# Two graph-attention layers followed by causal attention and mixture-of-experts

A Trainium2 kernel in Tile, and a series of changes to it. Each change is traced through the code, then its result is given.

The kernel counts edges between 625 nodes with PE matmuls of one-hot and step tiles into the PSUM tile `cps`, interleaved with the first layer's projection. `prepare` builds the pairs of a group on the Vector and Scalar engines, `tally` loads the group's tile number on PE and multiplies the pairs, and `decode` unpacks each row tile of `cps` into three column fields of `C`. `Messages` then uses `C` as mask and weight of the graph attention, and a causal attention, a router and expert matmuls follow. `tc.manual_schedule` holds PE, Vector and Scalar to the written order in the counting part, and Tile's dependencies and tag slots order the engines against each other.

## The inputs

The reference program's inputs, by name, type and shape:

~~~text
x: float32 [625, 768]
src: int32 [20000]
dst: int32 [20000]
L0_gnn_W1: float32 [768, 1024]
L0_gnn_a_src1: float32 [4, 256]
L0_gnn_a_dst1: float32 [4, 256]
L0_gnn_b1: float32 [1024]
L0_gnn_g1: float32 [1024]
L0_gnn_be1: float32 [1024]
L0_gnn_Wr1: float32 [768, 1024]
L0_gnn_br1: float32 [1024]
L0_gnn_W2: float32 [1024, 768]
L0_gnn_a_src2: float32 [1, 768]
L0_gnn_a_dst2: float32 [1, 768]
L0_gnn_b2: float32 [768]
L0_gnn_g2: float32 [768]
L0_gnn_be2: float32 [768]
L0_gnn_Wr2: float32 [1024, 768]
L0_gnn_br2: float32 [768]
L0_ffn_ln1_g: float32 [768]
L0_ffn_ln1_b: float32 [768]
L0_ffn_ln2_g: float32 [768]
L0_ffn_ln2_b: float32 [768]
L0_ffn_Wq: float32 [12, 768, 64]
L0_ffn_Wk: float32 [12, 768, 64]
L0_ffn_Wv: float32 [12, 768, 64]
L0_ffn_Wp: float32 [768, 768]
L0_ffn_bp: float32 [768]
L0_ffn_Wg: float32 [768, 8]
L0_ffn_W1: float32 [8, 768, 3072]
L0_ffn_b1: float32 [8, 3072]
L0_ffn_W2: float32 [8, 3072, 768]
L0_ffn_b2: float32 [8, 768]
~~~

## The kernel

This version passes the check below. Parts that the changes do not touch are left out, as marked.

~~~python
from contextlib import ExitStack, nullcontext
import concourse.bass as bass
import concourse.tile as tile
from concourse import mybir
from concourse.bass import ds
from concourse.masks import make_identity
from concourse._compat import with_exitstack
F32 = mybir.dt.float32
F16 = mybir.dt.float16
BF16 = mybir.dt.bfloat16
I32 = mybir.dt.int32
U32 = mybir.dt.uint32
AF = mybir.ActivationFunctionType
OP = mybir.AluOpType
AX = mybir.AxisListType
PSUM = bass.MemoryType.PSUM
DRAM = bass.MemoryType.DRAM
N = 625
R = 125
T = N // R
XR = 120
D = 768
KD = D // 128
HC = 1024
KH = HC // 128
HEADS, HID = 4, 256
NE = 20000
EJ = NE // R
GJ = 4
G = EJ // GJ
GE = R * GJ
MAXIN = 126
SH = -(-N // 3)
FIELD = 256.0
SH2 = (N + 1) // 2
FIELD2 = 4096.0
PART = 16
ROUND = 12582912.0
H, HS = 12, 64
E, DF = 8, 3072
B = 128
NS = E + N // B
AHEAD = 24
WARM = 20
SHUFFLE = (0, 3, 2, 4, 1, 5, 6, 7)
Q = 32
U = B // Q + 1
TA = 3
RE = 640
NR = E * RE + 2 * B
FC = 1024
NFC = DF // FC
NK = DF // 128
BH = E * NK // 2
BLK = FC // 128
NEG = -1.0e30
EPS = 1e-5
ORDER = mybir.DependencyInfo(mybir.DependencyClass.Sync, mybir.DependencyReason.DATA)
def row_bcast(v, n):
    return bass.AP(tensor=v.tensor, offset=v.offset, ap=[[0, B], [1, n]])
@with_exitstack
def gnn_moe_kernel(ctx: ExitStack, tc: tile.TileContext, p, out):
    nc = tc.nc
    const = ctx.enter_context(tc.tile_pool(name="const", bufs=1))
    keep = ctx.enter_context(tc.tile_pool(name="keep", bufs=1))
    small = ctx.enter_context(tc.tile_pool(name="small", bufs=4))
    dram = ctx.enter_context(tc.tile_pool(name="dram", bufs=1, space=DRAM))
    early = ctx.enter_context(ExitStack())
    wp = early.enter_context(tc.tile_pool(name="wp", bufs=4))
    xg = dram.tile([NR, D], F32, name="xg")
    xr = dram.tile([NR, D + 1], F32, name="xr")
    xid_all = keep.tile([128, T, D + 1], F32, name="xid")
    xid = xid_all[:R]
    x = xid[:, :, :D]
    bT_all = keep.tile([128, E * NK], F32, name="bT_all")
    nc.gpsimd.iota(xid.bitcast(I32)[:, :, D:D + 1].rearrange("p t o -> p (t o)"),
                   pattern=[[R, T]], base=0, channel_multiplier=1)
    def wload(name, k, n, src):
        w = wp.tile([128, 3072], F32, tag="w", name=name)
        v = w[:, :k * n].rearrange("p (k n) -> p k n", k=k)
        nc.sync.dma_start(v, src)
        return v
    def halves(name, w, k, n):
        r = k // 2 * 128
        return [wload(f"{name}{i}", k // 2, n,
                      w[i * r:(i + 1) * r, :].rearrange("(k p) n -> p k n", p=128))
                for i in range(2)]
    def part(w, k, c, i, n):
        return w[c * 2 // k][:, c % (k // 2), i * n:(i + 1) * n]
    ident = const.tile([128, 128], F32, name="ident")
    make_identity(nc, ident)
    eps = const.tile([128, 1], F32, name="eps")
    nc.vector.memset(eps, EPS)
    eps2 = const.tile([128, 1], F32, name="eps2")
    nc.vector.memset(eps2, EPS * EPS)
    nc.scalar.activation(small.tile([R, 1], F32, name="sd"), eps[:R], AF.Sqrt)
    before32 = const.tile([R, R], F32, name="before32")
# ... lines 98 to 100 left out
    before = const.tile([R, R], BF16, name="before")
    nc.vector.tensor_copy(before, before32)
    ones = const.tile([R, R], BF16, name="ones")
    nc.vector.memset(ones, 1.0)
    idr = ident[:R, :R]
    def norm_stats(a, n):
        st = small.tile([R, 2, 6], F32, name="st")
        for i in range(2):
            nc.vector.bn_stats(st[:, i, :], a[:, i * (n // 2):(i + 1) * (n // 2)])
        mv = small.tile([R, 2], F32, name="mv")
        nc.vector.bn_aggr(mv, st.rearrange("p a b -> p (a b)"))
        sd = small.tile([R, 1], F32, name="sd")
        nc.scalar.activation(sd, mv[:, 1:2], AF.Sqrt, bias=eps[:R])
        rs = small.tile([R, 1], F32, name="rstd")
        nc.vector.reciprocal(rs, sd)
        return mv[:, 0:1], rs
    def norm_affine(o, a, n, g, b):
        mu, rs = norm_stats(a, n)
        nc.vector.scalar_tensor_tensor(o, a, mu, g, op0=OP.subtract, op1=OP.mult)
        nc.vector.scalar_tensor_tensor(o, o, rs, b, op0=OP.mult, op1=OP.add)
    def load_vector(b, v):
        nc.gpsimd.dma_start(b, row_bcast(v, D))
        return b[:R]
    def cols(t):
        return slice(t * R, (t + 1) * R)
    with tc.tile_pool(name="gnn", bufs=1) as gp:
        C = gp.tile([R, T, N], F32, name="C")
        yT = gp.tile([128, T * D], F32, tag="yT", name="yT")[:, :KD * N]
        yT = yT.rearrange("p (k n) -> p k n", k=KD)
        xl = gp.tile([R, T, HC], F32, tag="xl", name="xl1")
        rows = gp.tile([R, HEADS, N], F32, tag="rows", name="rows1")
        al = gp.tile([R, 2, T, HEADS], F32, tag="al", name="al1")
        def load_bc(tag, v, n, eng=nc.gpsimd):
            b = gp.tile([B, D if tag == "bc4" else HC], F32, tag=tag, name=tag)
            eng.dma_start(b[:, :n], row_bcast(v, n))
            return b[:R, :n]
        def residual(t):
            pr = gp.tile([R, HC], F32, name="pr", bufs=3)
            def half(i, pp):
                for c in range(KD):
                    nc.tensor.matmul(pp[:R, :], yT[:, c, cols(t)], part(wr1, KD, c, i, 512),
                                     start=(c == 0), stop=(c == KD - 1))
                return pr[:, i * 512:(i + 1) * 512]
            return pr, half
        def raised(rows, al, t, h):
            z = gp.tile([R, N], F32, name="z", bufs=4)
            nc.scalar.activation(z, rows[:, h, :], AF.Identity, bias=al[:, 1, t, h:h + 1])
            return z
        def leaky(z):
            nc.vector.scalar_tensor_tensor(z, z, 0.2, z, op0=OP.mult, op1=OP.max)
            return z
        def lifted(rows, al, t, h):
            return leaky(raised(rows, al, t, h))
        with tc.tile_pool(name="oneh", bufs=12) as op_, \
                tc.tile_pool(name="cps", bufs=1, space=PSUM) as cps_, \
                tc.tile_pool(name="pps", bufs=3, space=PSUM) as pps:
            bb = []
            flat = op_.tile([2 * G, GE + MAXIN], F32, name="flat", bufs=1)
            for i, (n, eng) in enumerate((("dst", nc.sync), ("src", nc.scalar))):
                eng.dma_start(flat.bitcast(I32)[i * G:(i + 1) * G, :GE],
                              p[n].rearrange("(g e) -> g e", e=GE))
            def xload(eng, t):
                eng.dma_start(x[:XR, t, :], p["x"][t * R:t * R + XR, :])
# ... lines 164 to 178 left out
            for i in range(2):
                bb.append(op_.tile([BH, 128], F32, name=f"bb{i}", bufs=1))
                nc.sync.dma_start(bb[i], p["L0_ffn_b1"].rearrange("e (k p) -> (e k) p", p=128)
                                  [i * BH:(i + 1) * BH, :])
            def etile(shape, name, dtype=F32):
                return op_.tile([R] + shape, dtype, name=name, bufs=1)
# ... lines 185 to 192 left out
            nc.vector.memset(zeros, 0.0)
            unround = etile([1], "unround")
            nc.vector.memset(unround, -ROUND)
            cps = cps_.tile([R, T, 512], F32, name="cps")
            counting = ExitStack()
            ah = counting.enter_context(tc.tile_pool(name="ahead", bufs=AHEAD))
            engines = {mybir.EngineType[n] for n in ("PE", "DVE", "Activation")}
            ordered = ExitStack()
            ordered.enter_context(tc.manual_schedule(engines=engines))
            def clear(n):
                for t in range(T):
                    nc.tensor.matmul(cps[:, t, :n], zeros[:, :R], zeros[:, :n], start=True,
                                     stop=False, skip_group_check=True)
            def step(n, at, on_act):
                o = ah.tile([R, n], F16, name=f"step{n}", bufs=2 if n > R + SH else None)
# ... lines 208 to 212 left out
            def target(n, at, weight):
                o = ah.tile([R, n], F16, name=f"oh{n}", bufs=2 if n > R else None)
                nc.vector.tensor_scalar(o, iota[:, :n], at, weight, op0=OP.is_equal, op1=OP.mult)
                return o
            def pair(s, w, d, on_act):
                return target(R, d, w), step(SH + 1, s, on_act)
            def count(where, pair):
                nc.tensor.matmul(where, *pair, start=False, stop=False, skip_group_check=True)
            def places(src, weight, past):
# ... lines 222 to 239 left out
            pt = pps.tile([128, 512], F32, tag="p1", name="pt")
# ... lines 241 to 244 left out
            pt0 = pps.tile([128, 512], F32, tag="p1", name="pt0")
# ... lines 246 to 256 left out
            def deviation(t):
                st = small.tile([R, 2, 6], F32, name="st")
                for i in range(2):
                    nc.vector.bn_stats(st[:, i, :], x[:, t, i * (D // 2):(i + 1) * (D // 2)])
                mv = small.tile([R, 2], F32, name="mv")
                nc.vector.bn_aggr(mv, st.rearrange("p a b -> p (a b)"))
                sd = small.tile([R, 1], F32, name="sd")
                nc.scalar.activation(sd, mv[:, 1:2], AF.Sqrt, bias=eps[:R])
                return mv, sd
            def normalized(t, mv, sd):
                rs = small.tile([R, 1], F32, name="rstd")
                nc.vector.reciprocal(rs, sd)
                y = op_.tile([R, D], F32, name="y", bufs=2)
                nc.vector.tensor_scalar(y, x[:, t, :], mv[:, 0:1], rs, op0=OP.subtract, op1=OP.mult)
                return y
# ... lines 272 to 276 left out
            tli = op_.tile([1, G], I32, name="tli", bufs=1)
# ... lines 278 to 295 left out
            def overlaps():
                below = etile([T - 1, G], "below")
                nc.vector.tensor_tensor(below, tl[:, None, :].to_broadcast([R, T - 1, G]),
                                        tile_no[:, :, None].to_broadcast([R, T - 1, G]), op=OP.is_lt)
                cnt = etile([T - 1], "cntg")
                nc.vector.tensor_reduce(cnt, below, AX.X, OP.add)
                cnti = op_.tile([1, T - 1], I32, name="cnti", bufs=1)
                nc.vector.tensor_copy(cnti, cnt[0:1, :])
                for i in range(3):
                    rest.append(etile([T - 1, GJ], f"rest{i}"))
                for t in range(1, T):
                    last = nc.values_load(cnti[0:1, t - 1:t], engines=[mybir.EngineType.Pool],
                                          min_val=0, max_val=G)
                    for r, a in zip(rest, (padded["past"], padded["upper"], edges)):
                        nc.gpsimd.tensor_copy(r[:, t - 1, :],
                                              a[:, ds(last, 1), :].rearrange("p o j -> p (o j)"))
                    nc.gpsimd.tensor_scalar_add(rest[2][:, t - 1, :], rest[2][:, t - 1, :],
                                                -float(t * R))
            oki = op_.tile([1, 1], I32, name="oki", bufs=1)
            def examine():
                nc.vector.tensor_copy(flat[:G, GE:], ahead)
                bad = op_.tile([G, 2], F32, name="bad", bufs=1)
                for i, (d, op) in enumerate(((1, OP.is_gt), (MAXIN, OP.is_equal))):
                    m = op_.tile([G, GE], F32, name="wrong", bufs=1)
                    nc.vector.scalar_tensor_tensor(m, flat[:G, :GE], 1.0, flat[:G, d:d + GE],
                                                   op0=OP.mult, op1=op, accum_out=bad[:, i:i + 1])
                    yield
                one32 = op_.tile([G, 1], F32, name="one32", bufs=1)
                nc.vector.memset(one32, 1.0)
                ptot = pps.tile([128, 512], F32, tag="p1", name="ptot")
                for i in range(2):
                    nc.tensor.matmul(ptot[:1, 0:1], one32, bad[:, i:i + 1], start=(i == 0),
                                     stop=(i == 1))
                nc.vector.tensor_scalar(oki, ptot[:1, 0:1], 0.0, None, op0=OP.is_equal)
            def turn_y(y, t):
                def copies():
                    for k, tp in tps:
                        nc.scalar.copy(yT[:, k:k + 3, cols(t)], tp[:, :3, :R])
                tps = []
                for k in range(0, KD, 3):
                    tp = pps.tile([128, 4, 128], F32, tag="p1", name="tpy")
                    for i in range(3):
                        nc.tensor.transpose(tp[:, i, :R], y[:, (k + i) * 128:(k + i + 1) * 128], idr)
                    tps.append((k, tp))
                return copies
            def project1(t, i, pp=None, c0=0, c1=KD):
                if pp is None:
                    pp = pps.tile([128, 512], F32, tag="p1", name="pp1")
                for c in range(c0, c1):
                    nc.tensor.matmul(pp[:R, :], yT[:, c, cols(t)], part(w1, KD, c, i, 512),
                                     start=(c == 0), stop=(c == KD - 1))
                if c1 < KD:
                    return pp
                return lambda: nc.scalar.copy(xl[:, t, i * 512:(i + 1) * 512], pp[:R, :])
            def residual1(i):
                pp = pps.tile([128, 512], F32, tag="p1", name="ppr")
                o = res[0][1](i, pp)
                return lambda: nc.scalar.copy(o, pp[:R, :])
            def dots(t):
                for h in range(HEADS):
                    c = slice(h * HID, (h + 1) * HID)
                    for k, b in enumerate((bs, bd)):
                        junk = op_.tile([R, HID], F32, name="junk", bufs=2)
                        nc.vector.scalar_tensor_tensor(
                            junk, xl[:, t, c], 1.0, b[:, c], op0=OP.mult, op1=OP.mult,
                            accum_out=al[:, k, t, h:h + 1])
            def spread(t):
                tp = pps.tile([128, 4, 128], F32, tag="p1", name="tpa1")
                for h in range(HEADS):
                    nc.tensor.transpose(tp[:R, h, :R], al[:, 0, t, h:h + 1].to_broadcast([R, R]), idr)
                if t < T - 1:
                    nc.scalar.copy(rows[:, :, cols(t)], tp[:R, :, :R])
                return lambda: nc.scalar.copy(rows[:, :, cols(t)], tp[:R, :, :R])
            res = {0: residual(0)}
            def expert_biases():
                tb = pps.tile([128, 512], F32, tag="p1", name="tb")
                for i in range(2):
                    nc.tensor.transpose(tb[:, i * BH:(i + 1) * BH], bb[i], ident[:BH, :BH])
                nc.scalar.copy(bT_all, tb[:, :2 * BH])
            groups = iter(range(G))
            waiting = []
            def prepare(n):
                for g in [g for _, g in zip(range(n), groups)]:
                    waiting.append((g, [pair(*(a[:, g, j:j + 1] for a in (past, upper, drel)),
                                             j < GJ - 1 or g > 4 and g % 2 == 1)
                                        for j in range(GJ)]))
            def tally(held=None):
                def tile_of(g):
                    return nc.values_load(tli[0:1, g:g + 1], engines=[mybir.EngineType.PE],
                                          min_val=0, max_val=T - 1)
                if held is not None:
                    held = [tile_of(g) for g, _ in waiting]
                    yield
                while waiting:
                    g, pairs = waiting.pop(0)
                    at = held.pop(0) if held else tile_of(g)
                    where = cps[:, ds(at, 1), :SH + 1].rearrange("p o n -> p (o n)")
                    for pr_ in pairs:
                        count(where, pr_)
            def some(n):
                prepare(n)
                for _ in tally():
                    pass
            turned = turn_y(y, 0)
            turned()
            check = examine()
            part_sums = [project1(0, i, None, 0, KD // 2) for i in range(2)]
            some(3)
            overlaps()
            copied = [project1(0, i, pp, KD // 2) for i, pp in enumerate(part_sums)]
            some(2)
            y = normalized(1, *deviation(1))
            prepare(3)
            tallied = tally([])
            next(tallied)
            turned = turn_y(y, 1)
            for c in (*copied, turned):
                c()
            for _ in tallied:
                pass
            for t in range(1, T):
                copied = project1(t, 0)
                some(3)
                copied()
                dots(t - 1)
                if t + 1 < T:
                    dev = deviation(t + 1)
                copied = project1(t, 1)
                some(2)
                if t + 1 < T:
                    turned = turn_y(normalized(t + 1, *dev), t + 1)
                    some(3)
                    turned()
                copied()
                spread(t - 1)
                next(check, None)
                if t == 1:
                    expert_biases()
            copied = residual1(0)
            dots(T - 1)
            some(3)
            border = []
            for t in range(1, T):
                for j in range(GJ):
                    border.append((t, pair(*(r[:, t - 1, j:j + 1] for r in rest),
                                           j < (GJ - 1 if t < T - 2 else GJ // 2))))
                if t == T - 3:
                    copied()
            for t, b in border[:8]:
                count(cps[:, t, :SH + 1], b)
            rows_made = spread(T - 1)
            for t, b in border[8:]:
                count(cps[:, t, :SH + 1], b)
            copied = residual1(1)
            for _ in check:
                pass
            counting.close()
            ah = counting.enter_context(tc.tile_pool(name="decode", bufs=T))
            def decode(t):
                s = ah.tile([R, SH + 1], F32, name="s")
                nc.scalar.copy(s, cps[:, t, :SH + 1])
                yield
                d = ah.tile([R, SH], F32, name="d")
                nc.vector.tensor_tensor(d, s[:, :SH], s[:, 1:], op=OP.subtract)
                yield
                for k, unit in ((2, FIELD * FIELD), (1, FIELD)):
                    n = min(SH, N - k * SH)
                    field = C[:, t, k * SH:k * SH + n]
                    nc.vector.tensor_scalar(s[:, :n], d[:, :n], 1.0 / unit, ROUND, op0=OP.mult,
                                            op1=OP.add)
                    yield
                    nc.scalar.activation(field, s[:, :n], AF.Identity, bias=unround)
                    yield
                    low = C[:, t, :SH] if k == 1 else d
                    nc.vector.scalar_tensor_tensor(low[:, :n], field, -unit, d[:, :n],
                                                   op0=OP.mult, op1=OP.add)
                    yield
            def decode2(t):
                d = ah.tile([R, SH2], F32, name="d2", bufs=2)
                nc.scalar.copy(d, cps[:, t, 1:SH2 + 1])
                nc.vector.tensor_tensor(d, cps[:, t, :SH2], d, op=OP.subtract)
                hi = ah.tile([R, SH2], F32, name="hi2", bufs=2)
                nc.vector.tensor_scalar(hi, d, 1.0 / FIELD2, ROUND, op0=OP.mult, op1=OP.add)
                nc.scalar.activation(hi, hi, AF.Identity, bias=unround)
                nc.vector.scalar_tensor_tensor(d, hi, -FIELD2, d, op0=OP.mult, op1=OP.add)
                nc.vector.tensor_add(C[:, t, :SH2], C[:, t, :SH2], d)
                nc.vector.tensor_add(C[:, t, SH2:], C[:, t, SH2:], hi[:, :N - SH2])
            going = [decode(t) for t in range(T)]
            for d in going:
                next(d)
            rows_made()
            def twice():
                for t in range(T + 1):
                    if t < T:
                        next(going[t])
                    if t:
                        next(going[t - 1])
            twice()
            for d in going:
                next(d)
            twice()
            for t, d in enumerate(going):
                if t == T - 1:
                    copied()
                next(d)
            for d in going:
                next(d)
            zs = [raised(rows, al, 0, h) for h in range(HEADS)]
            nc.scalar.activation(small.tile([R, 1], F32, name="sd"), eps[:R], AF.Exp)
            ok = nc.values_load(oki[0:1, 0:1], min_val=0, max_val=1)
            with tc.If(ok == 0):
                nc.vector.tensor_scalar(upper, src, float(SH2), None, op0=OP.is_ge)
# ... lines 508 to 529 left out
            ordered.close()
            counting.close()
        right = ctx.enter_context(ExitStack())
        sx = right.enter_context(tc.tile_pool(name="sx", bufs=1, side="right", reuse_waits="tile"))
        l1g = load_vector(sx.tile([B, D], F32, tag="xa", name="l1g"), p["L0_ffn_ln1_g"])
        l1b = load_vector(sx.tile([B, D + 1], F32, tag="ra", name="l1b")[:, :D], p["L0_ffn_ln1_b"])
        norms = keep.tile([R, T, 4], F32, name="norms")
        with tc.tile_pool(name="gw", bufs=2, reuse_waits="tile") as gw, \
                tc.tile_pool(name="gps", bufs=2, space=PSUM, reuse_waits="tile") as ps, \
                tc.tile_pool(name="hps", bufs=2, space=PSUM, reuse_waits="tile") as hps:
            def psum_half():
                return hps.tile([128, 512], F32, name="ph")
            def turn(dst, src, k, t):
                tp = ps.tile([128, 8, 128], F32, tag="p2", name="tp")
                for i in range(k):
                    nc.tensor.transpose(tp[:, i, :R], src[:, i * 128:(i + 1) * 128], idr)
                nc.scalar.copy(dst[:, :, cols(t)], tp[:, :k, :R])
            class Messages:
                def __init__(self, t, heads):
                    self.t, self.heads = t, heads
                    self.neg = gw.tile([R, N], F32, name="neg", bufs=1)
                    nc.vector.tensor_scalar(self.neg, C[:, t, :], 0.0, NEG, op0=OP.is_equal,
                                            op1=OP.mult)
                    self.tot = small.tile([R, HEADS], F32, name="tot")
                    self.z, self.zT, self.agg = {}, {}, None
                def peak(self, h, z):
                    m = small.tile([R, 2], F32, name="m")
                    nc.vector.tensor_tensor_reduce(z, z, self.neg, scale=1.0, scalar=-3.0e38,
                                                   op0=OP.add, op1=OP.max, accum_out=m[:, 0:1])
                    nc.vector.tensor_scalar_mul(m[:, 1:2], m[:, 0:1], -1.0)
                    nc.scalar.activation(z, z, AF.Exp, bias=m[:, 1:2])
                def mass(self, h, z):
                    self.weighed = nc.vector.scalar_tensor_tensor(
                        z, z, 1.0, C[:, self.t, :], op0=OP.mult, op1=OP.mult,
                        accum_out=self.tot[:, h:h + 1])
                    self.z[h] = z
                def weigh(self, h, rows, al):
                    z = lifted(rows, al, self.t, h)
                    self.peak(h, z)
                    self.mass(h, z)
                def turn(self, h):
                    tp = ps.tile([128, 8, 128], F32, tag="p2", name="tpz")
                    z = self.z.pop(h)
                    for s in range(T):
                        nc.tensor.transpose(tp[:R, s, :R], z[:, cols(s)], idr)
                    self.zT[h] = gw.tile([R, T, R], F32, name="zT")
                    nc.scalar.copy(self.zT[h], tp[:R, :T, :R])
                def gather(self, h, pieces, xl, tag="acc"):
                    if self.agg is None:
                        self.agg = ps.tile([128, 8, 128] if tag == "p2" else [128, 1024], F32,
                                           tag=tag, name="agg", bufs=1 if tag == "acc" else 2)
                        if tag == "p2":
                            self.agg = self.agg.rearrange("p a b -> p (a b)")
                    zT = self.zT.pop(h)
                    for c0, x0, n in pieces:
                        for s in range(T):
                            nc.tensor.matmul(self.agg[:R, c0:c0 + n], zT[:, s, :],
                                             xl[:, s, x0:x0 + n], start=(s == 0), stop=(s == T - 1))
                def inverse(self):
                    inv = small.tile([R, HEADS], F32, name="inv")
# ... lines 590 to 594 left out
            first_tile = ExitStack()
            first_tile.enter_context(tc.manual_schedule(engines=engines))
            w2 = halves("w2", p["L0_gnn_W2"], KH, D)
            br1 = load_bc("bc1", p["L0_gnn_br1"], HC)
            be1 = load_bc("bc0", p["L0_gnn_be1"], HC)
            h1T = gw.tile([128, KH, N], F32, name="h1T", bufs=1)
            msgs = {0: Messages(0, HEADS)}
            for h in range(HEADS + 1):
                if h < HEADS:
                    msgs[0].peak(h, leaky(zs[h]))
                if h:
                    msgs[0].mass(h - 1, zs[h - 1])
            def project_residual(t):
                res[t] = residual(t)
                for i in range(2):
                    ph = psum_half()
                    o = res[t][1](i, ph)
                    nc.vector.tensor_add(o, ph[:R, :], br1[:, i * 512:(i + 1) * 512])
            def messages(t, between=None):
                this, then = msgs[t], None
                if t + 1 < T:
                    then = msgs[t + 1] = Messages(t + 1, HEADS)
                for h in range(HEADS):
                    this.turn(h)
                    if then:
                        then.weigh(h, rows, al)
                    if h:
                        this.gather(h - 1, [((h - 1) * HID, (h - 1) * HID, HID)], xl)
                if between is not None:
                    turn(h1T, between, KH, t - 1)
                h = HEADS - 1
                this.gather(h, [(h * HID, h * HID, HID)], xl)
                inv = this.inverse()
                hw = gw.tile([R, HC], F32, tag="hw", name="hw1")
                for h in range(HEADS):
                    c = slice(h * HID, (h + 1) * HID)
                    nc.vector.scalar_tensor_tensor(hw[:, c], this.agg[:R, c], inv[:, h:h + 1],
                                                   b1[:, c], op0=OP.mult, op1=OP.add)
                norm_affine(hw, hw, HC, g1, be1)
                nc.vector.scalar_tensor_tensor(hw, hw, 0.0, res.pop(t)[0], op0=OP.max, op1=OP.add)
                return hw
            def project(t):
# ... lines 637 to 642 left out
                for s, b in enumerate((as2, ad2)):
                    junk = gw.tile([R, HC], F32, tag="hw", name="junk")
# ... lines 645 to 658 left out
            xl2 = gp.tile([128, T * D], F32, tag="yT", name="xl2")[:R]
            xl2 = xl2.rearrange("p (t d) -> p t d", t=T)
            al2 = gp.tile([R, 2, T, HEADS], F32, name="al2")
# ... lines 662 to 666 left out
            nc.scalar.activation(small.tile([R, 1], F32, name="sd"), eps[:R], AF.Exp)
# ... lines 668 to 682 left out
            rows2 = gp.tile([R, HEADS, N], F32, tag="rows", name="rows2")
            tp = ps.tile([128, 8, 128], F32, tag="p2", name="tpa")
# ... lines 685 to 687 left out
            def weigh2(t):
                msgs[t] = Messages(t, 1)
                msgs[t].weigh(0, rows2, al2)
            def finish2(t):
                m = msgs.pop(t)
                inv = m.inverse()
                hw = gw.tile([R, HC], F32, tag="hw", name="hw2")
# ... lines 695 to 723 left out
    pos = [keep.tile([R, 1], I32, name=f"pos{t}") for t in range(T)]
    nblk = keep.tile([1, 1], I32, name="nblk")
    table = keep.tile([1, 2, NS + 1], I32, name="table")
    first = keep.tile([1, 1], I32, name="first")
    sxt = right.enter_context(tc.tile_pool(name="sxt", bufs=1, side="right", reuse_waits="tile"))
    xaT = sxt.tile([128, KD, B], F32, name="xaT")
    pool, SP, PE = mybir.EngineType.Pool, mybir.EngineType.SP, mybir.EngineType.PE
    rt = ctx.enter_context(ExitStack())
    ap = rt.enter_context(tc.tile_pool(name="rt", bufs=1, side="right", reuse_waits="tile"))
    with tc.tile_pool(name="att", bufs=1, reuse_waits="tile") as a1, \
            tc.tile_pool(name="aw", bufs=3, reuse_waits="tile") as aw, \
            tc.tile_pool(name="aps", bufs=2, space=PSUM, reuse_waits="tile") as ps:
        bp, l2g, l2b = (load_vector(ap.tile([B, D], F32, tag=n, name=n), p["L0_ffn_" + m])
                        for n, m in (("bp", "bp"), ("l2g", "ln2_g"), ("l2b", "ln2_b")))
        wg = ap.tile([128, KD, E], F32, name="wg")
        nc.gpsimd.dma_start(wg, p["L0_ffn_Wg"].rearrange("(k p) e -> p k e", p=128))
        zt = ap.tile([B, D + 1], F32, tag="zt", name="zt")
        nc.vector.memset(zt[:, :D], 0.0)
        nc.gpsimd.iota(zt.bitcast(I32)[:, D:D + 1], pattern=[[0, 1]], base=N, channel_multiplier=0)
        def head_weights(name, w, which=(0, 1)):
            got = []
            for i in which:
                t_ = wp.tile([128, 3072], F32, tag="w", name=f"{name}{i}")
# ... lines 747 to 753 left out
        def turn(dst, src, k, t):
            for a in range(0, k, 3):
                tp = ps.tile([128, 512], F32, tag="tp", name="tp")
# ... lines 757 to 761 left out
        xx = ap.tile([R, T, D], F32, name="xx")
        hT = ap.tile([128, KD, N], F32, tag="xT", name="hT")
        def normed(t):
            nc.vector.tensor_scalar(xx[:, t, :], x[:, t, :], norms[:, t, 0:1], norms[:, t, 2:3],
                                    op0=OP.subtract, op1=OP.mult)
            nc.vector.tensor_add(xx[:, t, :], xx[:, t, :], bp)
        def first_norm(t):
            st = small.tile([R, 2, 6], F32, name="st1")
# ... lines 770 to 776 left out
            hw = aw.tile([R, D], F32, tag="eT0" if t % 2 else "e", name="h", bufs=1)
# ... lines 778 to 785 left out
        xa = sx.tile([B, D], F32, tag="xa", name="xa")
        ra = sx.tile([B, D + 1], F32, tag="ra", name="ra")
        later = a1.tile([R, N], F32, name="later")
# ... lines 789 to 791 left out
        v = a1.tile([R, T, D], F32, name="v")
        w = head_weights("L0_ffn_Wv", p["L0_ffn_Wv"])
        for t in range(T):
            for i in range(2):
                pp = ps.tile([128, 512], F32, tag="p1", name="pv")
# ... lines 797 to 809 left out
        for i in range(2):
            wpj.append(a1.tile([128, KD, 384], F32, name=f"wpj{i}"))
# ... lines 812 to 814 left out
        for buf, w in ((xg, D), (xr, D + 1)):
            v_ = buf.rearrange("(p b) d -> p b d", b=nb)
            for b in range(0, nb, 8):
                n = min(8, nb - b)
                s = nc.sync.dma_start(v_[:, b:b + n, :], zt[:, None, :w].to_broadcast([B, n, w]))
                tc.add_manual_dep(s.ins, v_done.ins.name, ORDER)
        h2 = ap.tile([R, T, D], F32, tag="xT", name="h2")
        lg = ap.tile([R, T, E], F32, name="lg")
        aT = a1.tile([128, KD, N], F32, tag="aT", name="aT")
        qk = {}
        def queries_keys(j):
            i, c0 = j // 3, (j % 3) * 128
            qk[j] = [aw.tile([128, N], F32, name=n, bufs=2) for n in ("qT", "kT")]
            for dst, w, scale in ((qk[j][0], wq[i], D ** -0.5), (qk[j][1], wk[i], 1.0)):
                for a, b in ((0, SH2), (SH2, N)):
                    pp = ps.tile([128, 512], F32, tag="p1", name="pq")
# ... lines 831 to 845 left out
        def weigh(j, part, apart=False):
            at, bank = places(part), places(part, 512)
            qT, kT = qk[j]
            sc = [ps.tile([128, 1024], F32, tag="sc", name="sc")[:R] for h in range(2)]
# ... lines 850 to 857 left out
            e = aw.tile([R, 2, 8 * R], F32, tag="e", name="e", bufs=1)
            of = aw.tile([R, 3, T, 2], F32, name="of")
# ... lines 860 to 879 left out
        def turn_probs(j, part, tag, both=False):
            e, at = weights.pop((j, part)), places(part)
            blocks = [(t, h, u) for t in part for h in range(2) for u in range(t + 1)]
            eT = aw.tile([128, len(blocks), R], F32, tag=f"eT{tag}", name="eT", bufs=1)[:R]
            for k in range(0, len(blocks), 4):
                tp = ps.tile([128, 512], F32, tag="p1" if both and k >= 8 else "tp", name="tpe")
# ... lines 886 to 894 left out
        def mix(j, tiles, tag="p1"):
            for some in tiles:
                o = ps.tile([128, 512], F32, tag=tag, name="o")
# ... lines 898 to 907 left out
        def tile_turned(src, dst):
            for k in range(0, KD, 3):
                tp = ps.tile([128, 512], F32, tag="tp", name="tp")
# ... lines 911 to 915 left out
        def turn_rows(dst, src, ps, part, copy):
            k0, k1 = ((0, 4), (4, KD))[part]
            tp = ps.tile([128, 512], F32, tag="tp", name="tpx").rearrange("p (k r) -> p k r", k=4)
# ... lines 919 to 923 left out
        def project(t, i, cs):
            if cs[0] == 0:
                po[t, i] = ps.tile([128, 512], F32, tag="p1", name="po")
# ... lines 927 to 929 left out
            if cs[-1] == KD - 1:
                xv = xx[:, t, i * 384:(i + 1) * 384]
                nc.vector.tensor_add(xv, xv, po.pop((t, i))[:R, :384])
                if i == 0:
                    stats[t] = small.tile([R, 2, 6], F32, name="st")
                nc.vector.bn_stats(stats[t][:, i, :], xv)
                if i == 1:
                    mv = small.tile([R, 2], F32, name="mv")
                    nc.vector.bn_aggr(mv, stats[t].rearrange("p a b -> p (a b)"))
                    sd = small.tile([R, 1], F32, name="sd")
                    nc.scalar.activation(sd, mv[:, 1:2], AF.Sqrt, bias=eps[:R])
                    stats[t] = mv, sd
        def second_norm(t):
# ... lines 943 to 946 left out
            rs = small.tile([R, 1], F32, name="rstd")
# ... lines 948 to 950 left out
        def gate_turn(t):
            h2T = ap.tile([B, D + 1], F32, tag="zt", name="h2T")
            h2T = h2T[:, :KD * R].rearrange("p (k t) -> p k t", k=KD)
            h2Ts[t] = tile_turned(h2[:, t, :], h2T)
        def gate(t):
            h2T = h2Ts.pop(t)
            pl = ps.tile([128, 512], F32, tag="tp", name="pl")
# ... lines 958 to 962 left out
        ef = ap.tile([R, T], F32, name="ef")
        oh = ap.tile([R, T, E], BF16, name="oh")
        io8 = ap.tile([R, E], F32, name="io8")
        nc.gpsimd.iota(io8, pattern=[[1, E]], base=0, channel_multiplier=0,
                       allow_small_or_imprecise_dtypes=True)
        origin = ap.tile([R, 1], F32, name="origin")
        def best(a):
            mx = small.tile([R, 8], F32, name="mx")
            nc.vector.max(mx, a)
            mi = small.tile([R, 8], U32, name="mi")
            nc.vector.max_index(mi, mx, a)
            return mi[:, 0:1]
        def choose(t):
            nc.vector.tensor_copy(ef[:, t:t + 1], best(lg[:, t, :]))
            nc.vector.tensor_scalar(oh[:, t, :], io8, ef[:, t:t + 1], None, op0=OP.is_equal)
        def choose_first():
            pc = ps.tile([128, 512], F32, tag="tp", name="pc")
            nc.tensor.matmul(pc[:R, :E], ones, oh[:, 0, :], start=True, stop=True)
            c0 = small.tile([R, E], F32, name="c0")
# ... lines 982 to 992 left out
        def send(t):
            pk = ps.tile([128, 512], F32, tag="tp", name="pk")
# ... lines 995 to 997 left out
            rank = small.tile([R, E], F32, name="rank")
            slot = small.tile([R, 1], F32, name="slot")
# ... lines 1000 to 1005 left out
        def send_sums(t):
            nc.vector.tensor_add(x[:, t, :], x[:, t, :], xx[:, t, :])
            scatter(xr, xid[:, t, :], t)
# ... lines 1009 to 1088 left out
    def piece(ew, l, c):
        (w2 if l else w1)[c] = ew.tile([128, FC // 128, D] if l else [128, KD, FC], F32,
                                       name=f"ew{l}_{c}")
    def load_half(to, e, c, k, **cond):
        return nc.sync.dma_start(to, W1[ds(e, 1), :, c * FC:(c + 1) * FC]
                                 .rearrange("o (p k) f -> p (o k) f", p=128)[:, k:k + 3], **cond)
# ... lines 1095 to 1101 left out
    def load_bias(e, **cond):
        nc.sync.dma_start(b2b, b2[ds(e, 1), :].to_broadcast([B, D]), **cond)
    ewa = ctx.enter_context(tc.tile_pool(name="ewa", bufs=1, reuse_waits="tile"))
    mw = ctx.enter_context(tc.tile_pool(name="mw", bufs=2, reuse_waits="tile"))
    sp = ctx.enter_context(tc.tile_pool(name="sps", bufs=2, space=PSUM, reuse_waits="tile"))
    routing = ctx.enter_context(ExitStack())
    ps = routing.enter_context(tc.tile_pool(name="rps", bufs=1, space=PSUM, reuse_waits="tile"))
# ... lines 1109 to 1112 left out
    b2b = mw.tile([B, D], F32, name="b2b", bufs=1)
    load_bias(first_e)
    hb = [mw.tile([128, 512], F32, name=f"hb{i}", bufs=1) for i in range(2)]
    hT = [mw.tile([128, 4, 128], F32, name=f"hT{c}", bufs=1) for c in range(2 * NFC)]
    pw = [sp.tile([128, 512], F32, name=f"pw{i}", bufs=1) for i in range(2)]
    rw = mw.tile([B, D + 1], F32, name="rw", bufs=1)
    iw, iq = (mw.tile([B, 1], I32, name=n, bufs=1) for n in ("iw", "iq"))
    def biases(e):
        bT = mw.tile([128, NK], F32, name="bT")
        of_e = bT_all.rearrange("p (e k) -> p e k", k=NK)[:, ds(e, 1), :]
        return bT, nc.vector.tensor_copy(bT, of_e.rearrange("p o k -> p (o k)"))
    def load_first(e, new):
        with tc.manual_schedule(engines={SP}):
            for c in range(NFC):
                load_piece(e, 0, c, cond=new)
    def load_second(e, new):
        with tc.manual_schedule(engines={SP}):
            for c in range(NFC):
                load_piece(e, 1, c, cond=new)
    class Wide:
        def __init__(self, M, xT, bT):
            self.M, self.xT, self.bT = M, xT, bT
            self.P = P = B // M
            self.C = 512 if P == 1 else FC // P
            self.n = DF // (self.C * P)
            self.K = self.C // 128
        def block(self, c, g, k):
            return 2 * k + c % 2 if self.P == 1 else g * self.K + k
        def into(self, c):
            M, P, C = self.M, self.P, self.C
            ph = sp.tile([128, 512], F32, name="ph")
# ... lines 1144 to 1154 left out
        def turn(self, c):
            M = self.M
            tp = sp.tile([128, 4, 128], F32, tag="tp", name="tph")
# ... lines 1158 to 1184 left out
        def end(self):
# ... lines 1186 to 1191 left out
            return mm
    def prepare(rows, idx, M):
        nc.vector.tensor_copy(idx[:M], rows.bitcast(I32)[:M, D:D + 1])
        nc.vector.tensor_add(rows[:M, :D], rows[:M, :D], b2b[:M])
    def add_up(rows, py, M):
        P = B // M
        yv = rows[:M, :D].rearrange("p (i c) -> p i c", i=2)
        w = 384 * min(P, 4) // 4
        for i in range(2):
            for g in range(P):
                for cc in range(4 // P):
                    cs = slice(cc * w, (cc + 1) * w)
                    nc.vector.tensor_add(yv[:, i, cs], yv[:, i, cs], py[i][g * M:(g + 1) * M, cs])
    def scatter_out(rows, idx, M):
        return nc.gpsimd.indirect_dma_start(
            out=out, out_offset=bass.IndirectOffsetOnAxis(ap=idx[:M], axis=0),
            in_=rows[:M, :D], in_offset=None, bounds_check=N - 1, oob_is_err=False)
    def first_step(xT, bT, rows):
        wide = Wide(B, xT, bT)
        with tc.manual_schedule(engines={PE}):
# ... lines 1212 to 1248 left out
    pc = ps.tile([128, 512], F32, tag="p1", name="cnt")
# ... lines 1250 to 1253 left out
    def row8(name, *shape, tag=None):
        return ap.tile([1, *shape], F32, name=name, tag=tag or name)
    def iota(name, pattern, *shape, base=0):
        a = row8(name, *shape)
        nc.gpsimd.iota(a, pattern=pattern, base=base, channel_multiplier=0,
                       allow_small_or_imprecise_dtypes=True)
        return a
# ... lines 1261 to 1351 left out
    ewb = ctx.enter_context(tc.tile_pool(name="ewb", bufs=1, reuse_waits="tile"))
# ... lines 1353 to 1357 left out
    def behind(s, first):
        tc.add_manual_dep(s.ins, first.ins.name, ORDER)
    free = xid_all.rearrange("p t d -> p (t d)")
    xb = free[:, :U * Q * KD].rearrange("p (b c) -> p b c", b=U)
    xT = free[:, U * Q * KD:2 * U * Q * KD].rearrange("p (k r) -> p k r", k=KD)
    def unit(w, b):
        return (w if b == 0 else (w + 2) >> 2 if b < 3 else w >> 2) & 1
    def rows_in(row, w=None):
        rows = xg[ds(row, U * Q), :].rearrange("(b r) (q c) -> b q r c", r=Q, q=4)
        for b in range(U):
            cond = {} if w is None else dict(cond=unit(w, b))
            nc.gpsimd.dma_start(xb[:, b, :], rows[b], **cond)
    def turn_next():
        return nc.vector.transpose(xT.rearrange("p j (b r) -> p b j r", r=Q),
                                   xb.rearrange("p b (r j) -> p b j r", r=Q))
# ... lines 1373 to 1377 left out
    sp2 = ctx.enter_context(tc.tile_pool(name="sp2", bufs=1, space=PSUM, reuse_waits="tile"))
    pq = [sp2.tile([128, 512], F32, name=f"pq{i}") for i in range(2)]
    mq = ctx.enter_context(tc.tile_pool(name="mq", bufs=1, reuse_waits="tile"))
    rq = mq.tile([2 * Q, D + 1], F32, name="rq")
    nc.vector.memset(rq, 0.0)
    idle = mq.tile([1, 8], F32, name="idle")
    rs = mq.tile([2 * Q, 2, 384], F32, name="rs")
    hq = mq.tile([128, NK, Q], F32, name="hq")
    def narrow(bT, *then):
        def into(c):
            ph = sp.tile([128, 4, 128], F32, tag="tp", name="phq").rearrange("p a b -> p (a b)")[:, :BLK * Q]
# ... lines 1389 to 1413 left out
        for i in range(2):
            nc.vector.tensor_add(rs[:, i, :], yq[:, i, :], pq[i][:2 * Q, :384])
            nc.vector.tensor_add(rs[:, i, :], rs[:, i, :], pq[i][2 * Q:, :384])
            nc.vector.tensor_add(yq[:Q, i, :], rs[:Q, i, :], rs[Q:, i, :])
    def word(i, *engines):
        return nc.values_load(table[0:1, 0, ds(i, 1)], min_val=0, max_val=2047,
                              **(dict(engines=engines) if engines else {}))
# ... lines 1421 to 1453 left out
        def scatter_narrow(*others):
            s = scatter_out(rq, iq, Q)
            for o in others:
                tc.declare_no_dep(s.ins, o.ins, reason="other rows")
            behind(s, first_load)
# ... lines 1459 to 1477 left out
_INS = [
# ... lines 1479 to 1484 left out
def kernel(**inputs):
# ... lines 1486 to 1492 left out
    for name in _INS:
        a = _np.ascontiguousarray(inputs[name])
        arrays[f"in_{name}_dram"] = a
        args[name] = nc.dram_tensor(f"in_{name}_dram", a.shape, _mybir.dt.from_np(a.dtype),
                                    kind="ExternalInput").ap()
    out = nc.dram_tensor("out_0_dram", (N, D), F32, kind="ExternalOutput").ap()
# ... lines 1499 to 1503 left out
~~~

## The check

Each version is built for the chip and then run in the instruction-level simulator with its race detector on. The run must end, and the outputs must be finite and agree with the reference within bounds. A version can fail by a data race (a PSUM bank conflict among them), a semaphore race, a deadlock, NaN or inf, wrong values, a read of memory that it has not written, or a refusal by the build. The simulator fills memory that was never written with NaN and refuses most reads of bytes that still belong to an earlier tile. Tile gives a tile its slot at its first write; tiles of one tag take their slots in the order in which the code first writes them, while other ready work may be reordered; a deadlock over slots is found when the kernel is built.

## Change 1, to the kernel above

~~~diff
--- before.py
+++ after.py
@@ -42,6 +42,7 @@
 NS = E + N // B
 AHEAD = 24
 WARM = 20
+FILL = 28
 SHUFFLE = (0, 3, 2, 4, 1, 5, 6, 7)
 Q = 32
 U = B // Q + 1
@@ -394,8 +395,7 @@
                         count(where, pr_)
             def some(n):
                 prepare(n)
-                for _ in tally():
-                    pass
+                tally()
             turned = turn_y(y, 0)
             turned()
             check = examine()
@@ -404,15 +404,11 @@
             overlaps()
             copied = [project1(0, i, pp, KD // 2) for i, pp in enumerate(part_sums)]
             some(2)
-            y = normalized(1, *deviation(1))
+            turned = turn_y(normalized(1, *deviation(1)), 1)
             prepare(3)
-            tallied = tally([])
-            next(tallied)
-            turned = turn_y(y, 1)
             for c in (*copied, turned):
                 c()
-            for _ in tallied:
-                pass
+            tally()
             for t in range(1, T):
                 copied = project1(t, 0)
                 some(3)
@@ -434,13 +430,10 @@
             copied = residual1(0)
             dots(T - 1)
             some(3)
-            border = []
-            for t in range(1, T):
-                for j in range(GJ):
-                    border.append((t, pair(*(r[:, t - 1, j:j + 1] for r in rest),
-                                           j < (GJ - 1 if t < T - 2 else GJ // 2))))
-                if t == T - 3:
-                    copied()
+            border = [(t, pair(*(r[:, t - 1, j:j + 1] for r in rest), j < GJ - 1))
+                      for t in range(1, T) for j in range(GJ)]
+            nc.scalar.activation(small.tile([R, 1], F32, name="sd"), eps[:R], AF.Exp)
+            copied()
             for t, b in border[:8]:
                 count(cps[:, t, :SH + 1], b)
             rows_made = spread(T - 1)
@@ -450,26 +443,24 @@
             for _ in check:
                 pass
             counting.close()
-            ah = counting.enter_context(tc.tile_pool(name="decode", bufs=T))
+            ah = counting.enter_context(tc.tile_pool(name="decode", bufs=3))
             def decode(t):
-                s = ah.tile([R, SH + 1], F32, name="s")
+                s = ah.tile([R, SH + 1], F32, name="s", bufs=T)
                 nc.scalar.copy(s, cps[:, t, :SH + 1])
                 yield
                 d = ah.tile([R, SH], F32, name="d")
                 nc.vector.tensor_tensor(d, s[:, :SH], s[:, 1:], op=OP.subtract)
-                yield
                 for k, unit in ((2, FIELD * FIELD), (1, FIELD)):
                     n = min(SH, N - k * SH)
                     field = C[:, t, k * SH:k * SH + n]
-                    nc.vector.tensor_scalar(s[:, :n], d[:, :n], 1.0 / unit, ROUND, op0=OP.mult,
+                    r = ah.tile([R, SH], F32, name="r")
+                    nc.vector.tensor_scalar(r[:, :n], d[:, :n], 1.0 / unit, ROUND, op0=OP.mult,
                                             op1=OP.add)
-                    yield
-                    nc.scalar.activation(field, s[:, :n], AF.Identity, bias=unround)
+                    nc.scalar.activation(field, r[:, :n], AF.Identity, bias=unround)
                     yield
                     low = C[:, t, :SH] if k == 1 else d
                     nc.vector.scalar_tensor_tensor(low[:, :n], field, -unit, d[:, :n],
                                                    op0=OP.mult, op1=OP.add)
-                    yield
             def decode2(t):
                 d = ah.tile([R, SH2], F32, name="d2", bufs=2)
                 nc.scalar.copy(d, cps[:, t, 1:SH2 + 1])
@@ -481,27 +472,19 @@
                 nc.vector.tensor_add(C[:, t, :SH2], C[:, t, :SH2], d)
                 nc.vector.tensor_add(C[:, t, SH2:], C[:, t, SH2:], hi[:, :N - SH2])
             going = [decode(t) for t in range(T)]
-            for d in going:
+            for d in going[:3]:
                 next(d)
             rows_made()
-            def twice():
-                for t in range(T + 1):
-                    if t < T:
-                        next(going[t])
-                    if t:
-                        next(going[t - 1])
-            twice()
-            for d in going:
-                next(d)
-            twice()
-            for t, d in enumerate(going):
-                if t == T - 1:
+            zs = []
+            for t in range(T + 2):
+                for i in range(min(t, T - 1), -1, -1):
+                    next(going[i], None)
+                if t + 3 < T:
+                    next(going[t + 3])
+                if t < HEADS:
+                    zs.append(lifted(rows, al, 0, t))
+                if t == HEADS:
                     copied()
-                next(d)
-            for d in going:
-                next(d)
-            zs = [raised(rows, al, 0, h) for h in range(HEADS)]
-            nc.scalar.activation(small.tile([R, 1], F32, name="sd"), eps[:R], AF.Exp)
             ok = nc.values_load(oki[0:1, 0:1], min_val=0, max_val=1)
             with tc.If(ok == 0):
                 nc.vector.tensor_scalar(upper, src, float(SH2), None, op0=OP.is_ge)
@@ -601,7 +584,7 @@
             msgs = {0: Messages(0, HEADS)}
             for h in range(HEADS + 1):
                 if h < HEADS:
-                    msgs[0].peak(h, leaky(zs[h]))
+                    msgs[0].peak(h, zs[h])
                 if h:
                     msgs[0].mass(h - 1, zs[h - 1])
             def project_residual(t):
~~~

The change calls `tally()` without a loop around it, merges the `raised` and `leaky` steps of `zs` into `lifted`, and rebuilds `decode` with a tile `r`, a three-slot pool and a staggered loop. Two things are to be checked: whether every group that `prepare` puts in `waiting` is counted into `cps` before `decode` reads it, and whether three slots cover the live `d` and `r` tiles.

`tally` still has a `yield` in its body, so `tally()` only builds a generator; no line of it runs until something iterates it. `some` calls it bare, and so does the line after `for c in (*copied, turned):`. The calls of `prepare` take 3, 2 and 3 groups, then 8 in each of turns 1 to 3, 5 in turn 4 and 3 after the loop, which is all G = 40. With GJ = 4 pairs each, `waiting.pop(0)` is never reached and 160 `count` matmuls are never issued. In the printed lines only the 16 `border` products are counted before `decode`.

In the staggered loop `decode(0)` last reads its `d` in turn 2 and `decode(3)` first writes its own in turn 3; `decode(1)` and `decode(4)` meet in turns 3 and 4. Each `r` is read by the activation right after its write. Three slots suffice.

So `nc.scalar.copy(s, cps[:, t, :SH + 1])` takes sums without the 40 groups. `C` is wrong, and `Messages` masks and weighs with it, so the output is wrong.

Verdict: it gives wrong values.

Result: the version gave wrong values.

~~~text
output 0 (625, 768): relative error 7.594e-01 (under 2e-2 is asked for); farthest at (93, 104): -8.672647476196289 for 3.871738910675049
~~~

## Change 2, to the kernel above

~~~diff
--- before.py
+++ after.py
@@ -404,15 +404,11 @@
             overlaps()
             copied = [project1(0, i, pp, KD // 2) for i, pp in enumerate(part_sums)]
             some(2)
-            y = normalized(1, *deviation(1))
+            turned = turn_y(normalized(1, *deviation(1)), 1)
             prepare(3)
-            tallied = tally([])
-            next(tallied)
-            turned = turn_y(y, 1)
             for c in (*copied, turned):
                 c()
-            for _ in tallied:
-                pass
+            tally()
             for t in range(1, T):
                 copied = project1(t, 0)
                 some(3)
~~~

The change drops the early `tile_of` loads for the three groups of `prepare(3)`, folds `normalized` into the `turn_y` call, and replaces the stepped `tallied` generator by a bare `tally()`. Two things are to be checked: whether those three groups in `waiting` are all counted into `cps` before it is decoded, and whether the `AHEAD` slots of `ahead` hold every pair prepared but not yet counted.

`tally` contains `yield`, so the bare `tally()` builds a generator and runs nothing: groups 5, 6 and 7 stay in `waiting`. In the first turn of `for t in range(1, T):`, `some(3)` appends groups 8, 9 and 10 and iterates its own `tally()`. That body loops `while waiting`, with `held` None, so it pops six groups in ascending order, loads each number with `tile_of(g)` and issues 24 `count` matmuls. Later `some` calls empty the list each time, the last one before `border` is built. `decode` stands after that, so all three groups are in `cps` when it reads.

`pair` gives one tile of 125 columns and one of SH + 1 = 210, so neither tag sets its own `bufs` and each has AHEAD = 24 slots. Groups 0 to 4 use pairs 0 to 19, counted in the first `some(3)` and `some(2)`. Pairs 20 to 43 then wait together: exactly 24. Pair 43 takes the slot of pair 19, whose `count` is written before `turn_y(..., 1)`, so no write needs a slot that a later matmul frees.

Verdict: it passes the check.

Result: the version passed the check.

## Change 3, on top of change 2

~~~diff
--- before.py
+++ after.py
@@ -142,15 +142,11 @@
                                      start=(c == 0), stop=(c == KD - 1))
                 return pr[:, i * 512:(i + 1) * 512]
             return pr, half
-        def raised(rows, al, t, h):
+        def lifted(rows, al, t, h):
             z = gp.tile([R, N], F32, name="z", bufs=4)
             nc.scalar.activation(z, rows[:, h, :], AF.Identity, bias=al[:, 1, t, h:h + 1])
-            return z
-        def leaky(z):
             nc.vector.scalar_tensor_tensor(z, z, 0.2, z, op0=OP.mult, op1=OP.max)
             return z
-        def lifted(rows, al, t, h):
-            return leaky(raised(rows, al, t, h))
         with tc.tile_pool(name="oneh", bufs=12) as op_, \
                 tc.tile_pool(name="cps", bufs=1, space=PSUM) as cps_, \
                 tc.tile_pool(name="pps", bufs=3, space=PSUM) as pps:
@@ -379,23 +375,17 @@
                     waiting.append((g, [pair(*(a[:, g, j:j + 1] for a in (past, upper, drel)),
                                              j < GJ - 1 or g > 4 and g % 2 == 1)
                                         for j in range(GJ)]))
-            def tally(held=None):
-                def tile_of(g):
-                    return nc.values_load(tli[0:1, g:g + 1], engines=[mybir.EngineType.PE],
-                                          min_val=0, max_val=T - 1)
-                if held is not None:
-                    held = [tile_of(g) for g, _ in waiting]
-                    yield
+            def tally():
                 while waiting:
                     g, pairs = waiting.pop(0)
-                    at = held.pop(0) if held else tile_of(g)
+                    at = nc.values_load(tli[0:1, g:g + 1], engines=[mybir.EngineType.PE], min_val=0,
+                                        max_val=T - 1)
                     where = cps[:, ds(at, 1), :SH + 1].rearrange("p o n -> p (o n)")
                     for pr_ in pairs:
                         count(where, pr_)
             def some(n):
                 prepare(n)
-                for _ in tally():
-                    pass
+                tally()
             turned = turn_y(y, 0)
             turned()
             check = examine()
@@ -430,13 +420,10 @@
             copied = residual1(0)
             dots(T - 1)
             some(3)
-            border = []
-            for t in range(1, T):
-                for j in range(GJ):
-                    border.append((t, pair(*(r[:, t - 1, j:j + 1] for r in rest),
-                                           j < (GJ - 1 if t < T - 2 else GJ // 2))))
-                if t == T - 3:
-                    copied()
+            border = [(t, pair(*(r[:, t - 1, j:j + 1] for r in rest), j < GJ - 1))
+                      for t in range(1, T) for j in range(GJ)]
+            nc.scalar.activation(small.tile([R, 1], F32, name="sd"), eps[:R], AF.Exp)
+            copied()
             for t, b in border[:8]:
                 count(cps[:, t, :SH + 1], b)
             rows_made = spread(T - 1)
@@ -446,26 +433,24 @@
             for _ in check:
                 pass
             counting.close()
-            ah = counting.enter_context(tc.tile_pool(name="decode", bufs=T))
+            ah = counting.enter_context(tc.tile_pool(name="decode", bufs=3))
             def decode(t):
-                s = ah.tile([R, SH + 1], F32, name="s")
+                s = ah.tile([R, SH + 1], F32, name="s", bufs=T)
                 nc.scalar.copy(s, cps[:, t, :SH + 1])
                 yield
                 d = ah.tile([R, SH], F32, name="d")
                 nc.vector.tensor_tensor(d, s[:, :SH], s[:, 1:], op=OP.subtract)
-                yield
                 for k, unit in ((2, FIELD * FIELD), (1, FIELD)):
                     n = min(SH, N - k * SH)
                     field = C[:, t, k * SH:k * SH + n]
-                    nc.vector.tensor_scalar(s[:, :n], d[:, :n], 1.0 / unit, ROUND, op0=OP.mult,
+                    r = ah.tile([R, SH], F32, name="r")
+                    nc.vector.tensor_scalar(r[:, :n], d[:, :n], 1.0 / unit, ROUND, op0=OP.mult,
                                             op1=OP.add)
-                    yield
-                    nc.scalar.activation(field, s[:, :n], AF.Identity, bias=unround)
+                    nc.scalar.activation(field, r[:, :n], AF.Identity, bias=unround)
                     yield
                     low = C[:, t, :SH] if k == 1 else d
                     nc.vector.scalar_tensor_tensor(low[:, :n], field, -unit, d[:, :n],
                                                    op0=OP.mult, op1=OP.add)
-                    yield
             def decode2(t):
                 d = ah.tile([R, SH2], F32, name="d2", bufs=2)
                 nc.scalar.copy(d, cps[:, t, 1:SH2 + 1])
@@ -477,27 +462,19 @@
                 nc.vector.tensor_add(C[:, t, :SH2], C[:, t, :SH2], d)
                 nc.vector.tensor_add(C[:, t, SH2:], C[:, t, SH2:], hi[:, :N - SH2])
             going = [decode(t) for t in range(T)]
-            for d in going:
+            for d in going[:3]:
                 next(d)
             rows_made()
-            def twice():
-                for t in range(T + 1):
-                    if t < T:
-                        next(going[t])
-                    if t:
-                        next(going[t - 1])
-            twice()
-            for d in going:
-                next(d)
-            twice()
-            for t, d in enumerate(going):
-                if t == T - 1:
+            zs = []
+            for t in range(T + 2):
+                for i in range(min(t, T - 1), -1, -1):
+                    next(going[i], None)
+                if t + 3 < T:
+                    next(going[t + 3])
+                if t < HEADS:
+                    zs.append(lifted(rows, al, 0, t))
+                if t == HEADS:
                     copied()
-                next(d)
-            for d in going:
-                next(d)
-            zs = [raised(rows, al, 0, h) for h in range(HEADS)]
-            nc.scalar.activation(small.tile([R, 1], F32, name="sd"), eps[:R], AF.Exp)
             ok = nc.values_load(oki[0:1, 0:1], min_val=0, max_val=1)
             with tc.If(ok == 0):
                 nc.vector.tensor_scalar(upper, src, float(SH2), None, op0=OP.is_ge)
@@ -597,7 +574,7 @@
             msgs = {0: Messages(0, HEADS)}
             for h in range(HEADS + 1):
                 if h < HEADS:
-                    msgs[0].peak(h, leaky(zs[h]))
+                    msgs[0].peak(h, zs[h])
                 if h:
                     msgs[0].mass(h - 1, zs[h - 1])
             def project_residual(t):
~~~

The change makes `tally` a plain function, merges `raised` and `leaky` into `lifted`, builds `border` in one list, and runs `decode` with a tile `r` and a three-slot pool in a staggered loop. Two things are to be checked: whether each `d` slot is free when a later `decode` first writes it, and whether the staggered loop runs every `decode` to its end before `C` is used.

In `decode` the first `next` fills `s`, the second writes `d`, the third updates and reads it, and the fourth reads it last. `for i in range(min(t, T - 1), -1, -1):` gives `decode(i)` those last three in turns i, i + 1 and i + 2. `decode(0)` leaves `d` in turn 2 and `decode(3)` first writes its `d` in turn 3; `decode(1)` leaves in turn 3 and `decode(4)` writes in turn 4. Three slots cover the tag. Each `r` is read by the activation directly after its write, and `s` has T = 5 slots.

First steps come from `going[:3]` and from `next(going[t + 3])` in turns 0 and 1. `decode(4)` then steps in turns 4, 5 and 6, and `range(T + 2)` ends at 6, so every generator finishes. Its steps write columns 418 to 624, 209 to 417 and 0 to 208 of `C`, and `Messages(0, HEADS)` is written after the loop.

`tally` has no `yield` now, so both bare calls count their groups. The 16 `border` pairs fit in 24 slots.

Verdict: it passes the check.

Result: the version passed the check.

## Change 4, on top of change 3

~~~diff
--- before.py
+++ after.py
@@ -142,11 +142,15 @@
                                      start=(c == 0), stop=(c == KD - 1))
                 return pr[:, i * 512:(i + 1) * 512]
             return pr, half
-        def lifted(rows, al, t, h):
+        def raised(rows, al, t, h):
             z = gp.tile([R, N], F32, name="z", bufs=4)
             nc.scalar.activation(z, rows[:, h, :], AF.Identity, bias=al[:, 1, t, h:h + 1])
+            return z
+        def leaky(z):
             nc.vector.scalar_tensor_tensor(z, z, 0.2, z, op0=OP.mult, op1=OP.max)
             return z
+        def lifted(rows, al, t, h):
+            return leaky(raised(rows, al, t, h))
         with tc.tile_pool(name="oneh", bufs=12) as op_, \
                 tc.tile_pool(name="cps", bufs=1, space=PSUM) as cps_, \
                 tc.tile_pool(name="pps", bufs=3, space=PSUM) as pps:
@@ -375,17 +379,23 @@
                     waiting.append((g, [pair(*(a[:, g, j:j + 1] for a in (past, upper, drel)),
                                              j < GJ - 1 or g > 4 and g % 2 == 1)
                                         for j in range(GJ)]))
-            def tally():
+            def tally(held=None):
+                def tile_of(g):
+                    return nc.values_load(tli[0:1, g:g + 1], engines=[mybir.EngineType.PE],
+                                          min_val=0, max_val=T - 1)
+                if held is not None:
+                    held = [tile_of(g) for g, _ in waiting]
+                    yield
                 while waiting:
                     g, pairs = waiting.pop(0)
-                    at = nc.values_load(tli[0:1, g:g + 1], engines=[mybir.EngineType.PE], min_val=0,
-                                        max_val=T - 1)
+                    at = held.pop(0) if held else tile_of(g)
                     where = cps[:, ds(at, 1), :SH + 1].rearrange("p o n -> p (o n)")
                     for pr_ in pairs:
                         count(where, pr_)
             def some(n):
                 prepare(n)
-                tally()
+                for _ in tally():
+                    pass
             turned = turn_y(y, 0)
             turned()
             check = examine()
@@ -394,11 +404,15 @@
             overlaps()
             copied = [project1(0, i, pp, KD // 2) for i, pp in enumerate(part_sums)]
             some(2)
-            turned = turn_y(normalized(1, *deviation(1)), 1)
+            y = normalized(1, *deviation(1))
             prepare(3)
+            tallied = tally([])
+            next(tallied)
+            turned = turn_y(y, 1)
             for c in (*copied, turned):
                 c()
-            tally()
+            for _ in tallied:
+                pass
             for t in range(1, T):
                 copied = project1(t, 0)
                 some(3)
~~~

The change splits `lifted` into `raised` and `leaky` again and makes `tally` a generator that can load the tile numbers of the waiting groups before `turn_y` and count them afterwards. Two things are to be checked: whether every call of `tally` is iterated until `waiting` is empty, and whether each value in `held` still belongs to the group popped with it when `count` uses it.

`tally` has a `yield`, so each call must be iterated. `some` does it with `for _ in tally():`; `held` is None there, the `yield` is skipped and `while waiting:` runs until the list is empty. The other call is `tallied = tally([])`. `next(tallied)` runs to the `yield`, and `for _ in tallied:` resumes it and runs the same loop to its end. These are all the calls in the printed lines, so `waiting` is empty after each.

An empty list is not None, so `tally([])` does load the numbers. The preceding `some(2)` left `waiting` empty and `prepare(3)` put groups 5, 6 and 7 in it, so `held` gets three values in that order. Between the `next` and the loop stand `turn_y(y, 1)` and the copies; neither calls `prepare` or pops. Both lists then lose index 0 together, three times, and each `at` goes with its own `g`.

`lifted` returns `leaky(raised(rows, al, t, h))`, the same activation and the same Vector instruction on the same `z`. `peak(h, zs[h])` adds no second leaky step.

Verdict: it passes the check.

Result: the version passed the check.

## Change 5, to the kernel above

~~~diff
--- before.py
+++ after.py
@@ -481,27 +481,19 @@
                 nc.vector.tensor_add(C[:, t, :SH2], C[:, t, :SH2], d)
                 nc.vector.tensor_add(C[:, t, SH2:], C[:, t, SH2:], hi[:, :N - SH2])
             going = [decode(t) for t in range(T)]
-            for d in going:
+            for d in going[:3]:
                 next(d)
             rows_made()
-            def twice():
-                for t in range(T + 1):
-                    if t < T:
-                        next(going[t])
-                    if t:
-                        next(going[t - 1])
-            twice()
-            for d in going:
-                next(d)
-            twice()
-            for t, d in enumerate(going):
-                if t == T - 1:
+            zs = []
+            for t in range(T + 2):
+                for i in range(min(t, T - 1), -1, -1):
+                    next(going[i], None)
+                if t + 3 < T:
+                    next(going[t + 3])
+                if t < HEADS:
+                    zs.append(lifted(rows, al, 0, t))
+                if t == HEADS:
                     copied()
-                next(d)
-            for d in going:
-                next(d)
-            zs = [raised(rows, al, 0, h) for h in range(HEADS)]
-            nc.scalar.activation(small.tile([R, 1], F32, name="sd"), eps[:R], AF.Exp)
             ok = nc.values_load(oki[0:1, 0:1], min_val=0, max_val=1)
             with tc.If(ok == 0):
                 nc.vector.tensor_scalar(upper, src, float(SH2), None, op0=OP.is_ge)
@@ -601,7 +593,7 @@
             msgs = {0: Messages(0, HEADS)}
             for h in range(HEADS + 1):
                 if h < HEADS:
-                    msgs[0].peak(h, leaky(zs[h]))
+                    msgs[0].peak(h, zs[h])
                 if h:
                     msgs[0].mass(h - 1, zs[h - 1])
             def project_residual(t):
~~~

The change replaces the passes over `going` by one staggered loop of `T + 2` turns, builds `zs` with `lifted` inside it, removes the `Exp` activation and hands `zs[h]` straight to `peak`. Two things are to be checked: whether the loop advances every `decode` generator through its last write to `C`, and whether each `zs` tile is made from complete `rows` with the leaky step applied exactly once.

`decode` here yields eight times: after `s`, after `d`, and three times in each of its two `k` passes. The field of `k` = 2 is written in step 4, that of `k` = 1 in step 7, and `C[:, t, :SH]` in step 8. The loop has T + 2 = 7 turns and advances `going[i]` in turns i to 6, which is 7 - i steps, after one first step. So `going[0]` gets 8 steps, and `going[1]` to `going[4]` get 7, 6, 5 and 4. Columns 0 to 208 of `C` stay unwritten for tiles 1 to 4, and columns 209 to 417 for tiles 2 to 4.

`rows_made()` fills the last columns of `rows` before the loop, and `spread` filled the others. `lifted` applies `leaky` once and `peak(h, zs[h])` adds none. The second place holds.

`Messages(0, HEADS)` finds its tile complete. `messages(0)` builds `Messages(1, HEADS)`, whose `tensor_scalar` into `self.neg` reads all 625 columns of `C[:, 1, :]`, and 209 of them were never written. Whatever those bytes hold would be taken as edge counts.

Verdict: it reads memory that it has not written, or goes out of bounds.

Result: the version read memory that it had not written, or went out of bounds.

~~~text
RuntimeError: Attempt to read data for sbuf tensor C_95 (id: 15) accessed memory that's partially uninitialized
~~~
